# A change to a kernel

A Trainium2 kernel in raw Bass. Each change is traced through the code before it is run; then its result is given, and at the end why.

## The inputs

The reference program's inputs, by name, type and shape:

~~~text
x: float32 [32, 32, 256]
cond_2048: float32 [32, 256]
L0_cond_W_ih: float32 [256, 768]
L0_cond_W_hh: float32 [256, 768]
L0_cond_b_ih: float32 [768]
L0_cond_b_hh: float32 [768]
L0_attn_Wq: float32 [2048, 256]
L0_attn_Wk: float32 [2048, 256]
L0_attn_Wv: float32 [2048, 256]
L0_attn_Wo: float32 [256, 2048]
L0_attn_bo: float32 [256]
L0_cond2_b: float32 [256]
L0_ffn_router_w: float32 [8, 256]
L0_ffn_w1: float32 [8, 256, 128]
L0_ffn_w2: float32 [8, 256, 128]
L0_ffn_w3: float32 [8, 128, 256]
~~~

## The kernel

This version passes the check below. Parts that the changes do not touch are left out, as marked.

~~~python
from contextlib import ExitStack
import concourse.bass as bass
from concourse import mybir
F32 = mybir.dt.float32
F16 = mybir.dt.float16
U32 = mybir.dt.uint32
ALU = mybir.AluOpType
ACT = mybir.ActivationFunctionType
AX = mybir.AxisListType
P = 128
BATCH, STEPS, DIM = 32, 32, 256
TOKENS = BATCH * STEPS
KC = DIM // P
HEADS, HEAD_DIM = 32, 64
HALF = HEAD_DIM // 2
PER_GROUP = P // HALF
GROUPS = HEADS // PER_GROUP
CB = 4
CW = DIM // CB
TILE_B = P // STEPS
TILES = TOKENS // P
BH = BATCH // 2
TH = TOKENS // 2
TILES_H = TILES // 2
HP = PER_GROUP // 2
VW = PER_GROUP * HEAD_DIM
EXPERTS, FF = 8, 128
CH_GROUPS = DIM // CB
QUARTERS = 4
QB = BATCH // QUARTERS
QT = TOKENS // QUARTERS
QTILES = QT // P
SPLIT = 256.0
QK_COLS = KC * 2 * DIM
V_COLS = KC * VW
WO_COLS = HP * DIM
W1_COLS = EXPERTS * KC * FF
W3_COLS = EXPERTS * DIM
RW_COLS = KC * EXPERTS
W1_AT, W2_AT, W3_AT = 0, W1_COLS, 2 * W1_COLS
QK_AT = W3_AT + W3_COLS
QK1_AT = QK_AT + QK_COLS
V_AT = QK1_AT + QK_COLS
WO_AT = V_AT + V_COLS
RW_AT = WO_AT + WO_COLS
SPLIT_COLS = RW_AT + RW_COLS
A_LOOPS = STEPS // 2
SPLIT_STEP = SPLIT_COLS // A_LOOPS
assert SPLIT_STEP * A_LOOPS == SPLIT_COLS
ROT = 6
TAB_MASK = ROT * STEPS
TAB_IDENT = TAB_MASK + STEPS
TAB_IOTA = TAB_IDENT + P
TAB_COLS = TAB_IOTA + EXPERTS
def block_kernel(nc: bass.Bass, x_t, h0, w_ih, w_hh, gate_bias, w_first, w_qk, w_v, w_o, bo, tables, w_conv, conv_b, out):
    ctx = ExitStack()
    with ctx:
        def sb(name, shape, dt=F32):
            return ctx.enter_context(nc.sbuf_tensor(name, shape, dt))
        def pb(name, shape):
            return ctx.enter_context(nc.psum_tensor(name, shape, F32))
        def sem(name):
            return ctx.enter_context(nc.semaphore(name))
        ps_s = pb("ps_s", [P, 2, 512])
        ps_qk = pb("ps_qk", [P, 4, 512])
        ps_o = pb("ps_o", [P, 2, 512])
        xT = sb("xT", [P, KC, STEPS + 2, BATCH])
        x2 = sb("x2", [P, KC, BATCH, STEPS])
        hs_hi = sb("hs_hi", [P, KC, BATCH, STEPS], F16)
        hs_lo = sb("hs_lo", [P, KC, BATCH, STEPS], F16)
        w_gru = sb("w_gru", [P, 2, KC, CB, 3 * CW])
        wih, whh = w_gru[:, 0], w_gru[:, 1]
        bias_raw = sb("bias_raw", [P, CB, 4 * CW])
        bias16 = sb("bias16", [P, CB, 4 * CW], F16)
        ones16 = sb("ones16", [P, BATCH], F16)
        x_now = sb("x_now", [P, 2, KC, BATCH])
        state = sb("state", [P, CW])
        stateT = sb("stateT", [P, 2, KC, BATCH])
        rz = sb("rz", [P, 2 * CW])
        cand = sb("cand", [P, 3, CW])
        blend = sb("blend", [P, 4, CW])
        arena = sb("arena", [P, SPLIT_COLS])
        w_hi = sb("w_hi", [P, SPLIT_COLS], F16)
        w_lo = sb("w_lo", [P, SPLIT_COLS], F16)
        split_by = sb("split_by", [P, 1])
# ... lines 86 to 91 left out
        k_bd = sb("k_bd", [P, 2, BATCH, PER_GROUP, STEPS])
# ... lines 93 to 129 left out
        iota = tab[:, TAB_IOTA:TAB_IOTA + EXPERTS]
        def qk_w(w, at, pair, k):
            a = at + (k * 2 + pair) * DIM
            return w[:, a:a + DIM]
        def v_w(w, k):
            return w[:, V_AT + k * VW:V_AT + (k + 1) * VW]
        def over(table, n):
            return table.rearrange("p (o t) -> p o t", o=1).broadcast_to([P, n, STEPS])
        gru_loaded = sem("gru_loaded")
        bias_loaded = sem("bias_loaded")
        first_loaded = sem("first_loaded")
        consts_loaded = sem("consts_loaded")
        qk_loaded = sem("qk_loaded")
        v_loaded = sem("v_loaded")
# ... lines 144 to 146 left out
        k_diag_zeroed = sem("k_diag_zeroed")
        pool_set = sem("pool_set")
        x_ready = sem("x_ready")
        x_projected = sem("x_projected")
        gates_ready = sem("gates_ready")
        rz_ready = sem("rz_ready")
        reset_done = sem("reset_done")
        cand_summed = sem("cand_summed")
        cand_ready = sem("cand_ready")
        z_ready = sem("z_ready")
        blend_ready = sem("blend_ready")
        state_new = sem("state_new")
        state_ready = sem("state_ready")
        hs_hi_saved = sem("hs_hi_saved")
        hs_saved = sem("hs_saved")
        w_scaled = sem("w_scaled")
        w_headed = sem("w_headed")
        w_split = sem("w_split")
        x2_updated = sem("x2_updated")
        qk_projected = sem("qk_projected")
# ... lines 167 to 217 left out
        block = ctx.enter_context(nc.Block())
        @block.sync
        def _(sp):
            sp.dma_start(xT[:, :, 0:STEPS, :], x_t).then_inc(gru_loaded, 16)
            sp.dma_start(wih[:, :, :, :], w_ih).then_inc(gru_loaded, 16)
            sp.dma_start(state[:, :], h0).then_inc(gru_loaded, 16)
            sp.dma_start(whh[:, :, :, :], w_hh).then_inc(gru_loaded, 16)
            sp.dma_start(tab[:, :], tables).then_inc(consts_loaded, 16)
            sp.dma_start(conv_bs[:, :], conv_b).then_inc(consts_loaded, 16)
            sp.dma_start(bo_s[:, :], bo).then_inc(consts_loaded, 16)
            sp.dma_start(arena[:, :], w_first).then_inc(first_loaded, 16)
            def load(raw, w, at, loaded):
                sp.dma_start(raw[:, :], w[bass.ds(at, 1)].rearrange("o p c -> p (o c)")).then_inc(loaded, 16)
            load(raw_qk, w_qk, 0, qk_loaded)
            load(raw_v, w_v, 0, v_loaded)
            load(raw_o, w_o, 0, o_loaded)
            sp.wait_ge(gates_ready, STEPS)
            sp.dma_start(conv_raw, w_conv).then_inc(conv_loaded, 16)
            with sp.Fori(1, GROUPS - 2) as j:
                sp.wait_ge(qk_w_ready, j)
                load(raw_qk, w_qk, j, qk_loaded)
                sp.wait_ge(v_w_ready, j)
                load(raw_v, w_v, j, v_loaded)
                sp.wait_ge(o_w_ready, j + 1)
                load(raw_o, w_o, j, o_loaded)
            sp.wait_ge(v_w_ready, GROUPS - 2)
            load(raw_v, w_v, GROUPS - 2, v_loaded)
            sp.wait_ge(o_w_ready, GROUPS - 1)
            load(raw_o, w_o, GROUPS - 2, o_loaded)
            with sp.Fori(0, QUARTERS) as n:
                sp.wait_ge(combined, n * EXPERTS + EXPERTS)
                sp.dma_start(out[bass.ds(n, 1)].rearrange("o q p c -> p (o q) c"), out_f[:, bass.ds(n * QTILES, QTILES), :])\
                    .then_inc(stored, 16)
            sp.wait_ge(stored, 16 * QUARTERS)
        @block.tensor
        def _(pe):
            def three(ps, a_hi, a_lo, b_hi, b_lo, first, last):
                pe.matmul(ps, a_lo, b_hi, start=first, stop=False)
                pe.matmul(ps, a_hi, b_lo, start=False, stop=False)
                return pe.matmul(ps, a_hi, b_hi, start=False, stop=last)
            def gru_step(t, u):
                for c in range(CB):
                    pe.matmul(ps_o[BATCH * c:BATCH * (c + 1), u, 0:4 * CW], ones16[:, :], bias16[:, c, :],
                              start=True, stop=False, skip_group_check=True)
                pe.wait_ge(x_ready, t + 1)
                for k in range(KC):
                    for c in range(CB):
                        mm = pe.matmul(ps_o[BATCH * c:BATCH * (c + 1), u, 0:3 * CW], x_now[:, u, k, :], wih[:, k, c, :],
                                       start=False, stop=False, skip_group_check=True)
                mm.then_inc(x_projected, 1)
                pe.wait_ge(state_ready, t + 1)
                for k in range(KC):
                    for c in range(CB):
                        mm = pe.matmul(ps_o[BATCH * c:BATCH * (c + 1), u, CW:4 * CW], stateT[:, 1 - u, k, :],
                                       whh[:, k, c, :], start=False, stop=(k == KC - 1), skip_group_check=True)
                mm.then_inc(gates_ready, 1)
            pe.wait_ge(gru_loaded, 64)
            pe.wait_ge(bias_ready, 3)
            with pe.Fori(0, A_LOOPS) as i:
                for u in range(2):
                    gru_step(i * 2 + u, u)
            def project_qk(j, half):
                at = QK1_AT if isinstance(j, int) and j == 1 else QK_AT
                for pair in range(2):
                    if half == 1 or (isinstance(j, int) and j == 1):
                        pe.wait_ge(qk_products, j * 4 + (2 * half + pair - 1))
                    for part in range(2):
                        for k in range(KC):
                            cols = slice(part * P, part * P + P)
                            mm = three(ps_qk[:, 2 * pair + part, :],
                                       qk_w(w_hi, at, pair, k)[:, cols], qk_w(w_lo, at, pair, k)[:, cols],
                                       hs_hi[:, k, half * BH:(half + 1) * BH, :], hs_lo[:, k, half * BH:(half + 1) * BH, :],
                                       k == 0, k == KC - 1)
                    mm.then_inc(qk_projected, 1)
            def project_v(j):
                for n in range(TILES // 2):
                    if n >= 2:
                        pe.wait_ge(v_ready, j * 4 + (n - 1))
                    elif not (isinstance(j, int) and j == 0):
                        pe.wait_ge(o_split, j * 4 + (n - 1))
                    for h in range(2):
                        tile = 2 * n + h
                        seqs = slice(tile * TILE_B, (tile + 1) * TILE_B)
                        for k in range(KC):
                            mm = three(ps_o[:, n % 2, h * VW:(h + 1) * VW],
                                       hs_hi[:, k, seqs, :], hs_lo[:, k, seqs, :],
                                       v_w(w_hi, k), v_w(w_lo, k), k == 0, k == KC - 1)
                    mm.then_inc(v_projected, 1)
            def score(g, half):
                pe.wait_ge(k_spread, g * 2 + (half + 1))
                pe.wait_ge(qk_rotated, g * 4 + (2 * half + 2))
                for tile in range(TILES_H):
                    for part in range(2):
                        for b in range(TILE_B):
                            seq = half * BH + tile * TILE_B + b
                            mm = pe.matmul(ps_s[STEPS * b:STEPS * (b + 1), half, tile * P:(tile + 1) * P],
                                           q_s[:, part, seq, :], k_bd[:, part, seq, :, :],
                                           start=(part == 0), stop=(part == 1), skip_group_check=True)
                mm.then_inc(scored, 1)
# ... lines 317 to 342 left out
            def group(g, scores=True, projections=True):
# ... lines 344 to 359 left out
                if projections:
                    project_qk(g + 2, 1)
            pe.wait_ge(w_split, A_LOOPS)
            pe.wait_ge(hs_saved, STEPS + 2)
            project_qk(0, 0)
            project_v(0)
            project_qk(0, 1)
            score(0, 0)
# ... lines 368 to 374 left out
            def turn_residual(tiles):
                for tile in tiles:
                    bank = (ps_s, ps_o)[tile // TILES_H]
                    at = tile % TILES_H * DIM
                    for m in range(KC):
                        a, b = divmod(at + m * P, 512)
                        mm = pe.matmul(bank[:, a, b:b + P], x2[:, m, tile * TILE_B:(tile + 1) * TILE_B, :], ident,
                                       start=True, stop=True)
                mm.then_inc(residual_turned, 1)
            def convolve(m):
                pe.wait_ge(x_split, m + 1)
# ... lines 386 to 392 left out
            def expand(n, e):
                for i, at in enumerate((W1_AT, W2_AT)):
                    for k in range(KC):
                        a = at + (e * KC + k) * FF
                        mm = three(ps_s[:, e % 2, i * QT:(i + 1) * QT], w_hi[:, a:a + FF], w_lo[:, a:a + FF],
                                   y_hi[:, k, bass.ds(n * QT, QT)], y_lo[:, k, bass.ds(n * QT, QT)], k == 0, k == KC - 1)
                mm.then_inc(expanded, 1)
# ... lines 400 to 441 left out
        def _(act):
            act.wait_ge(bias_zeroed, 1)
            for row in (0, 32):
                act.dma_start(bias_raw[row:row + 2, :, :], gate_bias).then_inc(bias_loaded, 16)
            nc.scalar.preload_act_table(ACT.Exp)
            act.wait_ge(gru_loaded, 64)
            act.wait_ge(consts_loaded, 48)
            with act.Fori(0, A_LOOPS) as i:
                for u in range(2):
                    t = i * 2 + u
                    act.wait_ge(gates_ready, t + 1)
                    nc.scalar.activation(rz[:, :], ps_o[:, u, CW:3 * CW], ACT.Tanh, scale=0.5).then_inc(rz_ready, 1)
                    act.wait_ge(cand_summed, t + 1)
                    nc.scalar.activation(cand[:, 2, :], cand[:, 1, :], ACT.Tanh).then_inc(cand_ready, 1)
            for m in range(KC):
                nc.scalar.activation(x2[:, m, :, :], xT[:, m, 0:STEPS, :].rearrange("p t b -> p b t"), ACT.Identity,
                                     bias=bo_s[:, m:m + 1]).then_inc(x2_updated, 2)
            def spread_k(j, half, heads):
                act.wait_ge(qk_rotated, j * 4 + (2 * half + 2))
                for h in heads:
                    rows = slice(HALF * h, HALF * (h + 1))
# ... lines 463 to 466 left out
            def exponent(g, half):
                act.wait_ge(shifted, g * 2 + (half + 1))
                nc.scalar.activation(prob[:, half, :, :], soft[:, half, :, :], ACT.Exp).then_inc(exp_ready, 1)
            def head_o(g, n):
                act.wait_ge(attended, g * 4 + (n + 1))
                half, hp = n // 2, n % 2
                nc.scalar.copy(o_hi[:, hp, half * TH:(half + 1) * TH], ps_o[:, hp, :]).then_inc(o_headed, 1)
            def take_v(j):
                for n in range(TILES // 2):
                    act.wait_ge(v_projected, j * 4 + (n + 1))
                    nc.scalar.copy(v_s[:, 2 * n:2 * n + 2, :], ps_o[:, n % 2, :]).then_inc(v_ready, 1)
# ... lines 478 to 516 left out
            def silu(n, e, first):
                act.wait_ge(expanded, n * EXPERTS + (e + 1))
                if not (first and e < 2):
                    act.wait_ge(hidden_ready, n * EXPERTS + (e - 1))
                nc.scalar.activation(gate_f[:, e % 2, :], ps_s[:, e % 2, 0:QT], ACT.Silu, scale=1.0 / SPLIT)\
                    .then_inc(silu_ready, 1)
            def head_hidden(n, e, first):
                act.wait_ge(hidden_ready, n * EXPERTS + (e + 1))
                if not (first and e < 2):
                    act.wait_ge(contracted, n * EXPERTS + (e - 1))
                nc.scalar.copy(hid_hi[:, e % 2, :], hid_f[:, e % 2, :]).then_inc(hidden_headed, 1)
            def quarter(n, first=False):
                for e in range(EXPERTS):
                    if first and e == 2:
                        act.wait_ge(margin_ready, 1)
                        nc.scalar.activation(route[:, :, 1:2], route[:, :, 0:1], ACT.Tanh, scale=0.5 / SPLIT)\
                            .then_inc(odds_ready, 1)
# ... lines 534 to 539 left out
        def _(dve):
            nc.vector.memset(bias_raw[:, :, :], 0.0).then_inc(bias_zeroed, 1)
            nc.vector.memset(ones16[:, :], 1.0).then_inc(bias_ready, 1)
            nc.vector.memset(k_bd[:, 0, :, :, :], 0.0).then_inc(k_diag_zeroed, 1)
            nc.vector.memset(k_bd[:, 1, :, :, :], 0.0).then_inc(k_diag_zeroed, 1)
            dve.wait_ge(bias_loaded, 32)
            nc.vector.tensor_copy(bias16[:, :, :], bias_raw[:, :, :]).then_inc(bias_ready, 1)
            dve.wait_ge(bias_ready, 2)
            nc.vector.tensor_tensor(bias16[32:64, :, :], bias_raw[32:64, :, :], bias16[32:64, :, :], ALU.subtract)\
                .then_inc(bias_ready, 1)
            dve.wait_ge(gru_loaded, 64)
            nc.vector.transpose(stateT[:, 1, :, :].rearrange("p e b -> p (e b)"), state[:, :]).then_inc(state_ready, 1)
            with dve.Fori(0, A_LOOPS) as i:
                for u in range(2):
                    t = i * 2 + u
                    r, z = rz[:, 0:CW], rz[:, CW:2 * CW]
                    dve.wait_ge(rz_ready, t + 1)
                    nc.vector.scalar_tensor_tensor(cand[:, 0, :], r, 1.0, ps_o[:, u, 3 * CW:4 * CW], ALU.add, ALU.mult)\
                        .then_inc(reset_done, 1)
                    nc.vector.tensor_scalar(blend[:, 0, :], z, -0.5, 0.5, ALU.mult, ALU.add)
                    dve.wait_ge(reset_done, t + 1)
                    nc.vector.scalar_tensor_tensor(cand[:, 1, :], cand[:, 0, :], 0.5, ps_o[:, u, 0:CW], ALU.mult, ALU.add)\
                        .then_inc(cand_summed, 1)
                    nc.vector.tensor_scalar(blend[:, 1, :], z, 0.5, 0.5, ALU.mult, ALU.add).then_inc(z_ready, 1)
                    dve.wait_ge(z_ready, t + 1)
                    nc.vector.tensor_tensor(blend[:, 2, :], blend[:, 1, :], state[:, :], ALU.mult).then_inc(blend_ready, 1)
                    dve.wait_ge(cand_ready, t + 1)
                    nc.vector.tensor_tensor(blend[:, 3, :], cand[:, 2, :], blend[:, 0, :], ALU.mult).then_inc(blend_ready, 1)
                    dve.wait_ge(blend_ready, t * 2 + 2)
                    nc.vector.tensor_tensor(state[:, :], blend[:, 3, :], blend[:, 2, :], ALU.add).then_inc(state_new, 1)
                    dve.wait_ge(hs_saved, t + 1)
                    dve.wait_ge(state_new, t + 1)
                    nc.vector.transpose(stateT[:, u, :, :].rearrange("p e b -> p (e b)"), state[:, :]).then_inc(state_ready, 1)
            def rotate(j, half, pair):
                n = 2 * half + pair
                dve.wait_ge(qk_projected, j * 4 + (n + 1))
                if isinstance(j, int) and j == 0:
                    if n >= 2:
                        dve.wait_ge(qk_rotated, n - 1)
                else:
                    dve.wait_ge(qk_rotated, j * 4 + (n - 1))
                cos, sin, neg = rot[3 * pair:3 * pair + 3]
                src = ps_qk[:, 2 * pair:2 * pair + 2, :].rearrange("p a (b t) -> p a b t", b=BH)
                into = prods[:, pair, :, :].rearrange("p n (a b t) -> p n a b t", a=2, b=BH)
                nc.vector.tensor_tensor(into[:, 0].rearrange("p a b t -> p (a b) t"), src.rearrange("p a b t -> p (a b) t"),
                                        over(cos, 2 * BH), ALU.mult)
                nc.vector.tensor_tensor(into[:, 1, 0], src[:, 1], over(neg, BH), ALU.mult)
                nc.vector.tensor_tensor(into[:, 1, 1], src[:, 0], over(sin, BH), ALU.mult).then_inc(qk_products, 1)
            rows = TILES_H * PER_GROUP
            def wide(a, half):
                return stats[:, half, a, :].rearrange("p (r o) -> p r o", o=1).broadcast_to([P, rows, STEPS])
            def softmax_front(g, half):
                dve.wait_ge(scored, g * 2 + (half + 1))
                nc.vector.tensor_tensor(soft[:, half, :, :], ps_s[:, half, :].rearrange("p (r t) -> p r t", t=STEPS),
                                        over(mask, rows), ALU.add).then_inc(masked, 1)
                dve.wait_ge(masked, g * 2 + (half + 1))
                nc.vector.tensor_reduce(stats[:, half, 0, :], soft[:, half, :, :], AX.X, ALU.max).then_inc(max_ready, 1)
                dve.wait_ge(max_ready, g * 2 + (half + 1))
                nc.vector.tensor_tensor(soft[:, half, :, :], soft[:, half, :, :], wide(0, half), ALU.subtract)\
                    .then_inc(shifted, 1)
            dve.wait_ge(pool_set, 1)
            def softmax_back(g, half):
                dve.wait_ge(exp_ready, g * 2 + (half + 1))
                nc.vector.tensor_reduce(stats[:, half, 1, :], prob[:, half, :, :], AX.X, ALU.add).then_inc(sum_ready, 1)
                dve.wait_ge(sum_ready, g * 2 + (half + 1))
                nc.vector.reciprocal(stats[:, half, 2, :], stats[:, half, 1, :]).then_inc(rsum_ready, 1)
                dve.wait_ge(rsum_ready, g * 2 + (half + 1))
                nc.vector.tensor_tensor(soft[:, half, :, :], prob[:, half, :, :], wide(2, half), ALU.mult)\
                    .then_inc(prob_ready, 1)
                dve.wait_ge(prob_ready, g * 2 + (half + 1))
                for b in range(TILE_B):
                    part = slice(STEPS * b, STEPS * (b + 1))
                    last = nc.vector.transpose(p_bd[part, half, :, STEPS * b:STEPS * (b + 1)], soft[part, half, :, :])
                last.then_inc(prob_turned, 1)
            def tail_o(g, n):
                half, hp = n // 2, n % 2
                dve.wait_ge(o_headed, g * 4 + (n + 1))
                cols = slice(half * TH, (half + 1) * TH)
                nc.vector.tensor_tensor(o_lo[:, hp, cols], ps_o[:, hp, :], o_hi[:, hp, cols], ALU.subtract)\
                    .then_inc(o_split, 1)
            def add_o(g, n):
                half, m = n // 2, n % 2
                dve.wait_ge(o_projected, g * 4 + (n + 1))
                part = x2[:, m, half * BH:(half + 1) * BH, :].rearrange("p b t -> p (b t)")
                nc.vector.scalar_tensor_tensor(part, ps_qk[:, 2 * m + half, :], 1.0 / (SPLIT * SPLIT), part,
                                               ALU.mult, ALU.add).then_inc(x2_updated, 1)
            def spread_conv(blocks):
                for c in blocks:
                    rows = slice(STEPS * c, STEPS * (c + 1))
                    nc.vector.tensor_copy(conv_bd[rows, :, c], conv_w[rows, :, :, :]).then_inc(conv_bd_ready, 1)
            def group(g, scores=True, projections=True):
                tail_o(g, 0)
# ... lines 632 to 636 left out
                if not scores:
                    spread_conv(range(1, CB))
                    return
                softmax_back(g + 1, 0)
                dve.wait_ge(x2_updated, g * 4 + 4)
                for n in range(4):
                    add_o(g, n)
                softmax_front(g + 1, 1)
                if projections:
# ... lines 646 to 652 left out
                    rotate(g + 2, 1, 0)
                    rotate(g + 2, 1, 1)
            dve.wait_ge(consts_loaded, 48)
            for half in range(2):
                for pair in range(2):
                    rotate(0, half, pair)
            softmax_front(0, 0)
# ... lines 660 to 670 left out
            def turn_x(m):
                dve.wait_ge(x2_updated, 4 * GROUPS + 3 + m)
                nc.vector.transpose(x_turned_f[:, m].rearrange("p b c -> p (b c)"), x2[:, m, :, :].rearrange("p b t -> p (b t)"))\
                    .then_inc(x_turned, 1)
            def tail_x(m):
                dve.wait_ge(x_headed, m + 1)
                nc.vector.tensor_tensor(xc_lo[:, m, :].rearrange("p (c b) -> p b c", b=BATCH), x_turned_f[:, m],
                                        xc_hi[:, m, :].rearrange("p (c b) -> p b c", b=BATCH), ALU.subtract)\
                    .then_inc(x_split, 1)
            def turn_y(m):
                dve.wait_ge(convolved, m + 1)
                nc.vector.transpose(y_turned_f[:, m], ps_qk[:, 2 * m:2 * m + 2, :].rearrange("p a (c b) -> p b (a c)", b=BATCH))\
                    .then_inc(y_turned, 1)
            def tail_y(m):
                dve.wait_ge(y_headed, m + 1)
                nc.vector.scalar_tensor_tensor(y_lo[:, m, :], y_turned_f[:, m].rearrange("p b t -> p (b t)"),
                                               conv_bs[:, m:m + 1], y_hi[:, m, :], ALU.add, ALU.subtract).then_inc(y_split, 1)
# ... lines 688 to 717 left out
                def every_expert(a):
                    return a.rearrange("p q (s o) -> p q s o", o=1).broadcast_to([P, TILES, 2, EXPERTS])
# ... lines 720 to 729 left out
            def hidden(n, e, first):
                dve.wait_ge(silu_ready, n * EXPERTS + (e + 1))
                if not (first and e < 2):
                    dve.wait_ge(hidden_split, n * EXPERTS + (e - 1))
                nc.vector.scalar_tensor_tensor(hid_f[:, e % 2, :], ps_s[:, e % 2, QT:2 * QT], 1.0 / SPLIT,
                                               gate_f[:, e % 2, :], ALU.mult, ALU.mult).then_inc(hidden_ready, 1)
            def tail_hidden(n, e):
                dve.wait_ge(hidden_headed, n * EXPERTS + (e + 1))
                nc.vector.tensor_tensor(hid_lo[:, e % 2, :], hid_f[:, e % 2, :], hid_hi[:, e % 2, :], ALU.subtract)\
                    .then_inc(hidden_split, 1)
# ... lines 740 to 767 left out
        def _(pool):
            nc.gpsimd.memset(split_by[:, :], SPLIT).then_inc(hs_saved, 2)
            nc.gpsimd.memset(xT[:, :, STEPS:STEPS + 2, :], 0.0).then_inc(o_w_ready, 1)
            nc.gpsimd.memset(p_bd[:, :, :, :], 0.0).then_inc(pool_set, 1)
            pool.wait_ge(pool_set, 1)
            pool.wait_ge(gru_loaded, 64)
            for u in range(2):
                nc.gpsimd.tensor_copy(x_now[:, u, :, :], xT[:, :, u, :]).then_inc(x_ready, 1)
            pool.wait_ge(first_loaded, 16)
            with pool.Fori(0, A_LOOPS) as i:
                cols = bass.ds(i * SPLIT_STEP, SPLIT_STEP)
                for u in range(2):
                    t = i * 2 + u
                    now = bass.ds(t, 1)
                    pool.wait_ge(x_projected, t + 1)
                    nc.gpsimd.tensor_copy(x_now[:, u, :, :], xT[:, :, bass.ds(t + 2, 1), :].rearrange("p k o b -> p k (o b)"))\
                        .then_inc(x_ready, 1)
                    pool.wait_ge(state_ready, t + 2)
                    hi = hs_hi[:, :, :, now].rearrange("p k b o -> p k (b o)")
                    lo = hs_lo[:, :, :, now].rearrange("p k b o -> p k (b o)")
                    nc.gpsimd.tensor_copy(hi, stateT[:, u, :, :]).then_inc(hs_hi_saved, 1)
                    if u == 0:
                        nc.gpsimd.tensor_tensor(arena[:, cols], arena[:, cols],
                                                split_by[:, 0:1].broadcast_to([P, SPLIT_STEP]), ALU.mult).then_inc(w_scaled, 1)
                    pool.wait_ge(hs_hi_saved, t + 1)
                    nc.gpsimd.tensor_tensor(lo, stateT[:, u, :, :], hi, ALU.subtract).then_inc(hs_saved, 1)
                    if u == 0:
                        pool.wait_ge(w_scaled, i + 1)
                        nc.gpsimd.tensor_copy(w_hi[:, cols], arena[:, cols]).then_inc(w_headed, 1)
                    else:
                        pool.wait_ge(w_headed, i + 1)
                        nc.gpsimd.tensor_tensor(w_lo[:, cols], arena[:, cols], w_hi[:, cols], ALU.subtract)\
                            .then_inc(w_split, 1)
            def add_products(j, half, pair):
                n = 2 * half + pair
                pool.wait_ge(qk_products, j * 4 + (n + 1))
                into = (q_s, k_s)[pair][:, :, half * BH:(half + 1) * BH, :].rearrange("p a b t -> p a (b t)")
                both = prods[:, pair, :, :].rearrange("p n (a c) -> p n a c", a=2)
                nc.gpsimd.tensor_tensor(into, both[:, 0], both[:, 1], ALU.add).then_inc(qk_rotated, 1)
            def split_weights(raw, at, order, ready):
                cols = raw.shape[1]
                head, tail = w_hi[:, at:at + cols], w_lo[:, at:at + cols]
                by = split_by[:, 0:1].broadcast_to([P, cols])
                nc.gpsimd.tensor_tensor(head, raw[:, :], by, ALU.mult).then_inc(w_headed, 1)
                pool.wait_ge(w_headed, order)
                nc.gpsimd.tensor_tensor(raw[:, :], raw[:, :], by, ALU.mult).then_inc(w_scaled, 1)
                pool.wait_ge(w_scaled, order)
                nc.gpsimd.tensor_tensor(tail, raw[:, :], head, ALU.subtract).then_inc(ready, 1)
            def products(j, half):
                for pair in range(2):
                    add_products(j, half, pair)
# ... lines 819 to 845 left out
def _tables(np):
# ... lines 847 to 850 left out
    for pair, scale in enumerate((HEAD_DIM ** -0.5 / SPLIT, 1.0 / SPLIT)):
        for n, table in enumerate((cos, sin, -sin)):
            at = (3 * pair + n) * STEPS
            t[:, at:at + STEPS] = np.tile(table * np.float32(scale), (P // HALF, 1))
# ... lines 855 to 859 left out
def kernel(**inputs):
# ... lines 861 to 864 left out
    con = np.ascontiguousarray
    x_t = con(a["x"].transpose(2, 1, 0).reshape(KC, P, STEPS, BATCH).transpose(1, 0, 2, 3))
    h0 = con(a["cond_2048"].reshape(BATCH, CB, CW).transpose(1, 0, 2).reshape(P, CW))
    w_ih = con(a["L0_cond_W_ih"].reshape(KC, P, 3, CB, CW).transpose(1, 0, 3, 2, 4)[:, :, :, [2, 0, 1]]
               .reshape(P, KC, CB, 3 * CW))
    def state_rows(w):
        return w.reshape(CB, KC, 32, -1).transpose(0, 2, 1, 3).reshape(P, KC, -1)
    w_hh = con(state_rows(a["L0_cond_W_hh"]).reshape(P, KC, 3, CB, CW).transpose(0, 1, 3, 2, 4)
               .reshape(P, KC, CB, 3 * CW))
    bi, bh = (a[n].reshape(3, CB, CW) for n in ("L0_cond_b_ih", "L0_cond_b_hh"))
    gate_bias = np.zeros((2, CB, 4 * CW), np.float32)
    for n, g in enumerate((2, 0, 1)):
        gate_bias[0, :, n * CW:(n + 1) * CW] = bi[g]
    for n, g in enumerate((0, 1, 2)):
        gate_bias[1, :, (n + 1) * CW:(n + 2) * CW] = bh[g]
    def rotary_rows(w):
        return w.reshape(GROUPS, PER_GROUP, 2, HALF, DIM).transpose(0, 2, 1, 3, 4).reshape(GROUPS, DIM, DIM)
    def row_chunks(w):
        return con(np.stack([state_rows(m.T) for m in w]).reshape(GROUPS, P, -1))
    w_qk = row_chunks(np.concatenate([rotary_rows(a["L0_attn_Wq"]), rotary_rows(a["L0_attn_Wk"])], 1))
    w_v = row_chunks(a["L0_attn_Wv"].reshape(GROUPS, VW, DIM))
    w_o = con(a["L0_attn_Wo"].T.reshape(GROUPS, HP, P, DIM).transpose(0, 2, 1, 3).reshape(GROUPS, P, WO_COLS))
    def up(w):
        return w.reshape(EXPERTS, KC, P, FF).transpose(2, 0, 1, 3).reshape(P, W1_COLS)
    w_first = con(np.concatenate([
        up(a["L0_ffn_w1"]), up(a["L0_ffn_w2"]), a["L0_ffn_w3"].transpose(1, 0, 2).reshape(P, W3_COLS),
        w_qk[0], w_qk[1], w_v[0], w_o[0], a["L0_ffn_router_w"].T.reshape(KC, P, EXPERTS).transpose(1, 0, 2).reshape(P, RW_COLS)], 1))
    padded = np.zeros((DIM, 2 * STEPS - 1), np.float32)
    padded[:, STEPS - 1:] = a["cond_2048"].T[:, ::-1]
    w_conv = np.stack([padded[:, STEPS - 1 - s:2 * STEPS - 1 - s] for s in range(STEPS)])
# ... lines 895 to 903 left out
    args = [nc.dram_tensor(f"{n}_dram", v.shape, mybir.dt.from_np(v.dtype), kind="ExternalInput").ap()
            for n, v in arrays.items()]
    out = nc.dram_tensor("out_dram", (QUARTERS, QTILES, P, DIM), F32, kind="ExternalOutput").ap()
# ... lines 907 to 910 left out
~~~

## The check

Each version is built for the chip and then run in the instruction-level simulator with its race detector on. The run must end, and the outputs must be finite and agree with the reference within bounds. A version can fail by a data race, a semaphore race, a deadlock, NaN or inf, wrong values, a read of memory that it has not written, or a refusal by the build. The simulator fills memory that was never written with NaN and refuses most reads of bytes that still belong to an earlier tile.

## Change 1, to the kernel above

~~~diff
--- before.py
+++ after.py
@@ -37,16 +37,21 @@
 W1_COLS = EXPERTS * KC * FF
 W3_COLS = EXPERTS * DIM
 RW_COLS = KC * EXPERTS
-W1_AT, W2_AT, W3_AT = 0, W1_COLS, 2 * W1_COLS
-QK_AT = W3_AT + W3_COLS
+QK_AT = 0
 QK1_AT = QK_AT + QK_COLS
 V_AT = QK1_AT + QK_COLS
 WO_AT = V_AT + V_COLS
 RW_AT = WO_AT + WO_COLS
-SPLIT_COLS = RW_AT + RW_COLS
+W1_AT = RW_AT + RW_COLS
+W2_AT = W1_AT + W1_COLS
+W3_AT = W2_AT + W1_COLS
+SPLIT_COLS = W3_AT + W3_COLS
 A_LOOPS = STEPS // 2
+A_HALF = A_LOOPS // 2
 SPLIT_STEP = SPLIT_COLS // A_LOOPS
 assert SPLIT_STEP * A_LOOPS == SPLIT_COLS
+CHUNK = STEPS // A_HALF
+X_FIRST = 8
 ROT = 6
 TAB_MASK = ROT * STEPS
 TAB_IDENT = TAB_MASK + STEPS
@@ -76,9 +81,10 @@
         x_now = sb("x_now", [P, 2, KC, BATCH])
         state = sb("state", [P, CW])
         stateT = sb("stateT", [P, 2, KC, BATCH])
-        rz = sb("rz", [P, 2 * CW])
+        reset = sb("reset", [P, CW])
+        update = sb("update", [P, CW])
         cand = sb("cand", [P, 3, CW])
-        blend = sb("blend", [P, 4, CW])
+        blend = sb("blend", [P, 3, CW])
         arena = sb("arena", [P, SPLIT_COLS])
         w_hi = sb("w_hi", [P, SPLIT_COLS], F16)
         w_lo = sb("w_lo", [P, SPLIT_COLS], F16)
@@ -137,7 +143,8 @@
             return table.rearrange("p (o t) -> p o t", o=1).broadcast_to([P, n, STEPS])
         gru_loaded = sem("gru_loaded")
         bias_loaded = sem("bias_loaded")
-        first_loaded = sem("first_loaded")
+        x_loaded = sem("x_loaded")
+        first_loaded = [sem(f"first_loaded{part}") for part in range(2)]
         consts_loaded = sem("consts_loaded")
         qk_loaded = sem("qk_loaded")
         v_loaded = sem("v_loaded")
@@ -148,12 +155,13 @@
         pool_set = sem("pool_set")
         x_ready = sem("x_ready")
         x_projected = sem("x_projected")
-        gates_ready = sem("gates_ready")
-        rz_ready = sem("rz_ready")
+        reset_gates = sem("reset_gates")
+        update_gates = sem("update_gates")
+        reset_ready = sem("reset_ready")
+        update_ready = sem("update_ready")
         reset_done = sem("reset_done")
         cand_summed = sem("cand_summed")
         cand_ready = sem("cand_ready")
-        z_ready = sem("z_ready")
         blend_ready = sem("blend_ready")
         state_new = sem("state_new")
         state_ready = sem("state_ready")
@@ -218,20 +226,23 @@
         block = ctx.enter_context(nc.Block())
         @block.sync
         def _(sp):
-            sp.dma_start(xT[:, :, 0:STEPS, :], x_t).then_inc(gru_loaded, 16)
-            sp.dma_start(wih[:, :, :, :], w_ih).then_inc(gru_loaded, 16)
             sp.dma_start(state[:, :], h0).then_inc(gru_loaded, 16)
-            sp.dma_start(whh[:, :, :, :], w_hh).then_inc(gru_loaded, 16)
+            sp.dma_start(xT[:, :, 0:X_FIRST, :], x_t[:, :, 0:X_FIRST, :]).then_inc(gru_loaded, 16)
+            sp.dma_start(wih, w_ih).then_inc(gru_loaded, 16)
+            sp.dma_start(whh, w_hh).then_inc(gru_loaded, 16)
+            sp.dma_start(xT[:, :, X_FIRST:STEPS, :], x_t[:, :, X_FIRST:STEPS, :]).then_inc(x_loaded, 16)
+            for part in range(2):
+                cols = slice(part * A_HALF * SPLIT_STEP, (part + 1) * A_HALF * SPLIT_STEP)
+                sp.dma_start(arena[:, cols], w_first[:, cols]).then_inc(first_loaded[part], 16)
             sp.dma_start(tab[:, :], tables).then_inc(consts_loaded, 16)
             sp.dma_start(conv_bs[:, :], conv_b).then_inc(consts_loaded, 16)
             sp.dma_start(bo_s[:, :], bo).then_inc(consts_loaded, 16)
-            sp.dma_start(arena[:, :], w_first).then_inc(first_loaded, 16)
             def load(raw, w, at, loaded):
                 sp.dma_start(raw[:, :], w[bass.ds(at, 1)].rearrange("o p c -> p (o c)")).then_inc(loaded, 16)
             load(raw_qk, w_qk, 0, qk_loaded)
             load(raw_v, w_v, 0, v_loaded)
             load(raw_o, w_o, 0, o_loaded)
-            sp.wait_ge(gates_ready, STEPS)
+            sp.wait_ge(update_gates, STEPS)
             sp.dma_start(conv_raw, w_conv).then_inc(conv_loaded, 16)
             with sp.Fori(1, GROUPS - 2) as j:
                 sp.wait_ge(qk_w_ready, j)
@@ -257,25 +268,50 @@
                 return pe.matmul(ps, a_hi, b_hi, start=False, stop=last)
             def gru_step(t, u):
                 for c in range(CB):
-                    pe.matmul(ps_o[BATCH * c:BATCH * (c + 1), u, 0:4 * CW], ones16[:, :], bias16[:, c, :],
+                    rows = slice(BATCH * c, BATCH * (c + 1))
+                    pe.matmul(ps_o[rows, u, 0:3 * CW], ones16[:, :], bias16[:, c, 0:3 * CW],
+                              start=True, stop=False, skip_group_check=True)
+                    pe.matmul(ps_s[rows, u, 0:CW], ones16[:, :], bias16[:, c, 3 * CW:4 * CW],
                               start=True, stop=False, skip_group_check=True)
                 pe.wait_ge(x_ready, t + 1)
-                for k in range(KC):
-                    for c in range(CB):
-                        mm = pe.matmul(ps_o[BATCH * c:BATCH * (c + 1), u, 0:3 * CW], x_now[:, u, k, :], wih[:, k, c, :],
-                                       start=False, stop=False, skip_group_check=True)
+                for bank, cols, w_cols in ((ps_o, slice(0, 2 * CW), slice(0, 2 * CW)), (ps_s, slice(0, CW), slice(2 * CW, 3 * CW))):
+                    for k in range(KC):
+                        for c in range(CB):
+                            mm = pe.matmul(bank[BATCH * c:BATCH * (c + 1), u, cols], x_now[:, u, k, :], wih[:, k, c, w_cols],
+                                           start=False, stop=False, skip_group_check=True)
                 mm.then_inc(x_projected, 1)
                 pe.wait_ge(state_ready, t + 1)
-                for k in range(KC):
-                    for c in range(CB):
-                        mm = pe.matmul(ps_o[BATCH * c:BATCH * (c + 1), u, CW:4 * CW], stateT[:, 1 - u, k, :],
-                                       whh[:, k, c, :], start=False, stop=(k == KC - 1), skip_group_check=True)
-                mm.then_inc(gates_ready, 1)
+                for bank, cols, w_cols, ready in ((ps_o, slice(CW, 3 * CW), slice(0, 2 * CW), reset_gates),
+                                                  (ps_s, slice(0, CW), slice(2 * CW, 3 * CW), update_gates)):
+                    for k in range(KC):
+                        for c in range(CB):
+                            mm = pe.matmul(bank[BATCH * c:BATCH * (c + 1), u, cols], stateT[:, 1 - u, k, :],
+                                           whh[:, k, c, w_cols], start=False, stop=(k == KC - 1), skip_group_check=True)
+                    mm.then_inc(ready, 1)
+            def project_chunk(chunk, pair):
+                steps = bass.ds(chunk * CHUNK, CHUNK)
+                pe.wait_ge(hs_saved, chunk * CHUNK + (CHUNK + 2))
+                for part in range(2):
+                    cols = slice(part * P, part * P + P)
+                    for k in range(KC):
+                        mm = three(ps_qk[:, 2 * pair + part, :].rearrange("p (b t) -> p b t", b=BH)[:, :, steps],
+                                   qk_w(w_hi, QK_AT, pair, k)[:, cols], qk_w(w_lo, QK_AT, pair, k)[:, cols],
+                                   hs_hi[:, k, 0:BH, steps], hs_lo[:, k, 0:BH, steps], k == 0, k == KC - 1)
+                return mm
             pe.wait_ge(gru_loaded, 64)
             pe.wait_ge(bias_ready, 3)
-            with pe.Fori(0, A_LOOPS) as i:
+            with pe.Fori(0, A_HALF) as i:
                 for u in range(2):
                     gru_step(i * 2 + u, u)
+            pe.wait_ge(w_split, A_HALF)
+            with pe.Fori(0, A_HALF - 1) as i:
+                for u in range(2):
+                    gru_step(i * 2 + (STEPS // 2 + u), u)
+                    project_chunk(i, u)
+            for u in range(2):
+                gru_step(STEPS - 2 + u, u)
+            for pair in range(2):
+                project_chunk(A_HALF - 1, pair).then_inc(qk_projected, 1)
             def project_qk(j, half):
                 at = QK1_AT if isinstance(j, int) and j == 1 else QK_AT
                 for pair in range(2):
@@ -361,7 +397,6 @@
                     project_qk(g + 2, 1)
             pe.wait_ge(w_split, A_LOOPS)
             pe.wait_ge(hs_saved, STEPS + 2)
-            project_qk(0, 0)
             project_v(0)
             project_qk(0, 1)
             score(0, 0)
@@ -445,14 +480,28 @@
                 act.dma_start(bias_raw[row:row + 2, :, :], gate_bias).then_inc(bias_loaded, 16)
             nc.scalar.preload_act_table(ACT.Exp)
             act.wait_ge(gru_loaded, 64)
+            for u in range(2):
+                nc.scalar.copy(x_now[:, u, :, :], xT[:, :, u, :]).then_inc(x_ready, 1)
+            for part in range(2):
+                with act.Fori(part * A_HALF, (part + 1) * A_HALF) as i:
+                    for u in range(2):
+                        t = i * 2 + u
+                        act.wait_ge(reset_gates, t + 1)
+                        nc.scalar.activation(reset[:, :], ps_o[:, u, CW:2 * CW], ACT.Tanh, scale=0.5).then_inc(reset_ready, 1)
+                        act.wait_ge(update_gates, t + 1)
+                        nc.scalar.activation(update[:, :], ps_s[:, u, 0:CW], ACT.Tanh, scale=0.5).then_inc(update_ready, 1)
+                        act.wait_ge(cand_summed, t + 1)
+                        nc.scalar.activation(cand[:, 2, :], cand[:, 1, :], ACT.Tanh).then_inc(cand_ready, 1)
+                        if u == 0:
+                            act.wait_ge(x_loaded, 16)
+                        act.wait_ge(x_projected, t + 1)
+                        nc.scalar.copy(x_now[:, u, :, :], xT[:, :, bass.ds(t + 2, 1), :].rearrange("p k o b -> p k (o b)"))\
+                            .then_inc(x_ready, 1)
+                        if u == 1:
+                            cols = bass.ds(i * SPLIT_STEP, SPLIT_STEP)
+                            act.wait_ge(first_loaded[part], 16)
+                            nc.scalar.activation(w_hi[:, cols], arena[:, cols], ACT.Copy, scale=SPLIT).then_inc(w_headed, 1)
             act.wait_ge(consts_loaded, 48)
-            with act.Fori(0, A_LOOPS) as i:
-                for u in range(2):
-                    t = i * 2 + u
-                    act.wait_ge(gates_ready, t + 1)
-                    nc.scalar.activation(rz[:, :], ps_o[:, u, CW:3 * CW], ACT.Tanh, scale=0.5).then_inc(rz_ready, 1)
-                    act.wait_ge(cand_summed, t + 1)
-                    nc.scalar.activation(cand[:, 2, :], cand[:, 1, :], ACT.Tanh).then_inc(cand_ready, 1)
             for m in range(KC):
                 nc.scalar.activation(x2[:, m, :, :], xT[:, m, 0:STEPS, :].rearrange("p t b -> p b t"), ACT.Identity,
                                      bias=bo_s[:, m:m + 1]).then_inc(x2_updated, 2)
@@ -540,8 +589,6 @@
         def _(dve):
             nc.vector.memset(bias_raw[:, :, :], 0.0).then_inc(bias_zeroed, 1)
             nc.vector.memset(ones16[:, :], 1.0).then_inc(bias_ready, 1)
-            nc.vector.memset(k_bd[:, 0, :, :, :], 0.0).then_inc(k_diag_zeroed, 1)
-            nc.vector.memset(k_bd[:, 1, :, :, :], 0.0).then_inc(k_diag_zeroed, 1)
             dve.wait_ge(bias_loaded, 32)
             nc.vector.tensor_copy(bias16[:, :, :], bias_raw[:, :, :]).then_inc(bias_ready, 1)
             dve.wait_ge(bias_ready, 2)
@@ -552,21 +599,22 @@
             with dve.Fori(0, A_LOOPS) as i:
                 for u in range(2):
                     t = i * 2 + u
-                    r, z = rz[:, 0:CW], rz[:, CW:2 * CW]
-                    dve.wait_ge(rz_ready, t + 1)
-                    nc.vector.scalar_tensor_tensor(cand[:, 0, :], r, 1.0, ps_o[:, u, 3 * CW:4 * CW], ALU.add, ALU.mult)\
+                    dve.wait_ge(reset_ready, t + 1)
+                    nc.vector.scalar_tensor_tensor(cand[:, 0, :], reset[:, :], 1.0, ps_o[:, u, 2 * CW:3 * CW], ALU.add, ALU.mult)\
                         .then_inc(reset_done, 1)
-                    nc.vector.tensor_scalar(blend[:, 0, :], z, -0.5, 0.5, ALU.mult, ALU.add)
                     dve.wait_ge(reset_done, t + 1)
                     nc.vector.scalar_tensor_tensor(cand[:, 1, :], cand[:, 0, :], 0.5, ps_o[:, u, 0:CW], ALU.mult, ALU.add)\
                         .then_inc(cand_summed, 1)
-                    nc.vector.tensor_scalar(blend[:, 1, :], z, 0.5, 0.5, ALU.mult, ALU.add).then_inc(z_ready, 1)
-                    dve.wait_ge(z_ready, t + 1)
-                    nc.vector.tensor_tensor(blend[:, 2, :], blend[:, 1, :], state[:, :], ALU.mult).then_inc(blend_ready, 1)
+                    dve.wait_ge(update_ready, t + 1)
+                    nc.vector.scalar_tensor_tensor(blend[:, 0, :], update[:, :], 1.0, state[:, :], ALU.add, ALU.mult)\
+                        .then_inc(blend_ready, 1)
+                    nc.vector.tensor_scalar(blend[:, 1, :], update[:, :], -0.5, 0.5, ALU.mult, ALU.add).then_inc(blend_ready, 1)
                     dve.wait_ge(cand_ready, t + 1)
-                    nc.vector.tensor_tensor(blend[:, 3, :], cand[:, 2, :], blend[:, 0, :], ALU.mult).then_inc(blend_ready, 1)
-                    dve.wait_ge(blend_ready, t * 2 + 2)
-                    nc.vector.tensor_tensor(state[:, :], blend[:, 3, :], blend[:, 2, :], ALU.add).then_inc(state_new, 1)
+                    dve.wait_ge(blend_ready, t * 3 + 2)
+                    nc.vector.tensor_tensor(blend[:, 2, :], cand[:, 2, :], blend[:, 1, :], ALU.mult).then_inc(blend_ready, 1)
+                    dve.wait_ge(blend_ready, t * 3 + 3)
+                    nc.vector.scalar_tensor_tensor(state[:, :], blend[:, 0, :], 0.5, blend[:, 2, :], ALU.mult, ALU.add)\
+                        .then_inc(state_new, 1)
                     dve.wait_ge(hs_saved, t + 1)
                     dve.wait_ge(state_new, t + 1)
                     nc.vector.transpose(stateT[:, u, :, :].rearrange("p e b -> p (e b)"), state[:, :]).then_inc(state_ready, 1)
@@ -598,7 +646,7 @@
                 nc.vector.tensor_tensor(soft[:, half, :, :], soft[:, half, :, :], wide(0, half), ALU.subtract)\
                     .then_inc(shifted, 1)
             dve.wait_ge(pool_set, 1)
-            def softmax_back(g, half):
+            def normalize(g, half):
                 dve.wait_ge(exp_ready, g * 2 + (half + 1))
                 nc.vector.tensor_reduce(stats[:, half, 1, :], prob[:, half, :, :], AX.X, ALU.add).then_inc(sum_ready, 1)
                 dve.wait_ge(sum_ready, g * 2 + (half + 1))
@@ -606,11 +654,15 @@
                 dve.wait_ge(rsum_ready, g * 2 + (half + 1))
                 nc.vector.tensor_tensor(soft[:, half, :, :], prob[:, half, :, :], wide(2, half), ALU.mult)\
                     .then_inc(prob_ready, 1)
+            def turn_probs(g, half):
                 dve.wait_ge(prob_ready, g * 2 + (half + 1))
                 for b in range(TILE_B):
                     part = slice(STEPS * b, STEPS * (b + 1))
                     last = nc.vector.transpose(p_bd[part, half, :, STEPS * b:STEPS * (b + 1)], soft[part, half, :, :])
                 last.then_inc(prob_turned, 1)
+            def softmax_back(g, half):
+                normalize(g, half)
+                turn_probs(g, half)
             def tail_o(g, n):
                 half, hp = n // 2, n % 2
                 dve.wait_ge(o_headed, g * 4 + (n + 1))
@@ -637,9 +689,11 @@
                 if not scores:
                     spread_conv(range(1, CB))
                     return
-                softmax_back(g + 1, 0)
+                normalize(g + 1, 0)
                 dve.wait_ge(x2_updated, g * 4 + 4)
-                for n in range(4):
+                add_o(g, 0)
+                turn_probs(g + 1, 0)
+                for n in range(1, 4):
                     add_o(g, n)
                 softmax_front(g + 1, 1)
                 if projections:
@@ -653,6 +707,7 @@
                     rotate(g + 2, 1, 0)
                     rotate(g + 2, 1, 1)
             dve.wait_ge(consts_loaded, 48)
+            dve.wait_ge(w_split, A_LOOPS)
             for half in range(2):
                 for pair in range(2):
                     rotate(0, half, pair)
@@ -769,35 +824,26 @@
             nc.gpsimd.memset(split_by[:, :], SPLIT).then_inc(hs_saved, 2)
             nc.gpsimd.memset(xT[:, :, STEPS:STEPS + 2, :], 0.0).then_inc(o_w_ready, 1)
             nc.gpsimd.memset(p_bd[:, :, :, :], 0.0).then_inc(pool_set, 1)
-            pool.wait_ge(pool_set, 1)
-            pool.wait_ge(gru_loaded, 64)
-            for u in range(2):
-                nc.gpsimd.tensor_copy(x_now[:, u, :, :], xT[:, :, u, :]).then_inc(x_ready, 1)
-            pool.wait_ge(first_loaded, 16)
-            with pool.Fori(0, A_LOOPS) as i:
-                cols = bass.ds(i * SPLIT_STEP, SPLIT_STEP)
-                for u in range(2):
-                    t = i * 2 + u
-                    now = bass.ds(t, 1)
-                    pool.wait_ge(x_projected, t + 1)
-                    nc.gpsimd.tensor_copy(x_now[:, u, :, :], xT[:, :, bass.ds(t + 2, 1), :].rearrange("p k o b -> p k (o b)"))\
-                        .then_inc(x_ready, 1)
-                    pool.wait_ge(state_ready, t + 2)
-                    hi = hs_hi[:, :, :, now].rearrange("p k b o -> p k (b o)")
-                    lo = hs_lo[:, :, :, now].rearrange("p k b o -> p k (b o)")
-                    nc.gpsimd.tensor_copy(hi, stateT[:, u, :, :]).then_inc(hs_hi_saved, 1)
-                    if u == 0:
-                        nc.gpsimd.tensor_tensor(arena[:, cols], arena[:, cols],
-                                                split_by[:, 0:1].broadcast_to([P, SPLIT_STEP]), ALU.mult).then_inc(w_scaled, 1)
-                    pool.wait_ge(hs_hi_saved, t + 1)
-                    nc.gpsimd.tensor_tensor(lo, stateT[:, u, :, :], hi, ALU.subtract).then_inc(hs_saved, 1)
-                    if u == 0:
-                        pool.wait_ge(w_scaled, i + 1)
-                        nc.gpsimd.tensor_copy(w_hi[:, cols], arena[:, cols]).then_inc(w_headed, 1)
-                    else:
-                        pool.wait_ge(w_headed, i + 1)
-                        nc.gpsimd.tensor_tensor(w_lo[:, cols], arena[:, cols], w_hi[:, cols], ALU.subtract)\
-                            .then_inc(w_split, 1)
+            for part in range(2):
+                nc.gpsimd.memset(k_bd[:, part, :, :, :], 0.0).then_inc(k_diag_zeroed, 1)
+            pool.wait_ge(k_diag_zeroed, 2)
+            for part in range(2):
+                with pool.Fori(part * A_HALF, (part + 1) * A_HALF) as i:
+                    cols = bass.ds(i * SPLIT_STEP, SPLIT_STEP)
+                    for u in range(2):
+                        t = i * 2 + u
+                        now = bass.ds(t, 1)
+                        pool.wait_ge(state_ready, t + 2)
+                        hi = hs_hi[:, :, :, now].rearrange("p k b o -> p k (b o)")
+                        lo = hs_lo[:, :, :, now].rearrange("p k b o -> p k (b o)")
+                        nc.gpsimd.tensor_copy(hi, stateT[:, u, :, :]).then_inc(hs_hi_saved, 1)
+                        pool.wait_ge(hs_hi_saved, t + 1)
+                        nc.gpsimd.tensor_tensor(lo, stateT[:, u, :, :], hi, ALU.subtract).then_inc(hs_saved, 1)
+                    pool.wait_ge(w_headed, i + 1)
+                    nc.gpsimd.tensor_tensor(arena[:, cols], arena[:, cols],
+                                            split_by[:, 0:1].broadcast_to([P, SPLIT_STEP]), ALU.mult).then_inc(w_scaled, 1)
+                    pool.wait_ge(w_scaled, i + 1)
+                    nc.gpsimd.tensor_tensor(w_lo[:, cols], arena[:, cols], w_hi[:, cols], ALU.subtract).then_inc(w_split, 1)
             def add_products(j, half, pair):
                 n = 2 * half + pair
                 pool.wait_ge(qk_products, j * 4 + (n + 1))
@@ -869,14 +915,14 @@
                .reshape(P, KC, CB, 3 * CW))
     def state_rows(w):
         return w.reshape(CB, KC, 32, -1).transpose(0, 2, 1, 3).reshape(P, KC, -1)
-    w_hh = con(state_rows(a["L0_cond_W_hh"]).reshape(P, KC, 3, CB, CW).transpose(0, 1, 3, 2, 4)
+    w_hh = con(state_rows(a["L0_cond_W_hh"]).reshape(P, KC, 3, CB, CW).transpose(0, 1, 3, 2, 4)[:, :, :, [0, 2, 1]]
                .reshape(P, KC, CB, 3 * CW))
     bi, bh = (a[n].reshape(3, CB, CW) for n in ("L0_cond_b_ih", "L0_cond_b_hh"))
     gate_bias = np.zeros((2, CB, 4 * CW), np.float32)
-    for n, g in enumerate((2, 0, 1)):
+    for n, g in ((0, 2), (1, 0), (3, 1)):
         gate_bias[0, :, n * CW:(n + 1) * CW] = bi[g]
-    for n, g in enumerate((0, 1, 2)):
-        gate_bias[1, :, (n + 1) * CW:(n + 2) * CW] = bh[g]
+    for n, g in ((1, 0), (2, 2), (3, 1)):
+        gate_bias[1, :, n * CW:(n + 1) * CW] = bh[g]
     def rotary_rows(w):
         return w.reshape(GROUPS, PER_GROUP, 2, HALF, DIM).transpose(0, 2, 1, 3, 4).reshape(GROUPS, DIM, DIM)
     def row_chunks(w):
@@ -887,8 +933,8 @@
     def up(w):
         return w.reshape(EXPERTS, KC, P, FF).transpose(2, 0, 1, 3).reshape(P, W1_COLS)
     w_first = con(np.concatenate([
-        up(a["L0_ffn_w1"]), up(a["L0_ffn_w2"]), a["L0_ffn_w3"].transpose(1, 0, 2).reshape(P, W3_COLS),
-        w_qk[0], w_qk[1], w_v[0], w_o[0], a["L0_ffn_router_w"].T.reshape(KC, P, EXPERTS).transpose(1, 0, 2).reshape(P, RW_COLS)], 1))
+        w_qk[0], w_qk[1], w_v[0], w_o[0], a["L0_ffn_router_w"].T.reshape(KC, P, EXPERTS).transpose(1, 0, 2).reshape(P, RW_COLS),
+        up(a["L0_ffn_w1"]), up(a["L0_ffn_w2"]), a["L0_ffn_w3"].transpose(1, 0, 2).reshape(P, W3_COLS)], 1))
     padded = np.zeros((DIM, 2 * STEPS - 1), np.float32)
     padded[:, STEPS - 1:] = a["cond_2048"].T[:, ::-1]
     w_conv = np.stack([padded[:, STEPS - 1 - s:2 * STEPS - 1 - s] for s in range(STEPS)])
~~~

### Trace

1. Hunks in order.
- Constants: weight blocks reordered with QK at 0; `A_HALF`, `CHUNK`, `X_FIRST` added.
- Buffers: `rz` becomes `reset` and `update`; `blend` has 3 slots.
- Semaphores: `x_loaded`, two `first_loaded`, `reset_gates`, `update_gates`, `reset_ready` and `update_ready` arrive; `gates_ready`, `rz_ready` and `z_ready` go.
- SP: xT and arena loads are split; the conv load waits on `update_gates`.
- PE: the z gate moves to ps_s; `project_chunk` fills ps_qk during the recurrence and replaces `project_qk(0, 0)`.
- ACT: two tanh calls, the `x_now` copies, and `w_hi`.
- DVE: k_bd memsets leave; new blend algebra; `normalize`/`turn_probs` split around `add_o(g, 0)`; a `w_split` wait.
- Pool: k_bd memsets arrive; x copies and `w_hi` leave.
- Host: gate, bias and `w_first` orders.

2. Constants. QK_COLS = 2·2·256 = 1024, V = 512, WO = 2·256 = 512, RW = 16, and W1, W2, W3 = 2048 each. The sum is 2048+512+512+16+6144 = 9232 = 16·577, so the assert holds. `w_first` concatenates qk0, qk1, v, o, router, w1, w2, w3, which is the offset order. A_HALF = 8, CHUNK = 4. Net space falls by CW floats, and three semaphores are added.

3. Gate columns. `w_ih` order is n, r, z. ps_o receives n in 0:64 and r in 64:128; ps_s receives z. `w_hh` is now r, n, z, so `slice(CW, 3 * CW)` receives r in 64:128 and hidden n in 128:192, and ps_s z. Biases: slot 0 is bi[n], slot 1 bi[r]+bh[r], slot 2 bh[n], slot 3 both z. DVE reads hidden n at 2CW:3CW and input n at 0:CW. All agree.

4. Algebra. z = 0.5(tanh+1). blend0 = (tanh+1)·state, blend1 = 0.5−0.5·tanh = 1−z, blend2 = cand·blend1, and the state is 0.5·blend0+blend2. `blend_ready` gains 3 per step: at t=0 the waits are 2 and 3, at t=16 50 and 51, at t=31 95 and 96. `update` is overwritten only after `update_gates` t+2, which follows `state_ready` t+2, hence both reads.

5. Are the PSUM bits right? Each bias matmul has `start=True` in its own quadrant of ps_o[u] and of ps_s[u], and the rest add without start. The Trainium skill's PSUM page makes the clear per bank and quadrant, so ps_o and ps_s do not disturb one another. Correct.

6. Bank collisions. After `reset_gates` PE writes ps_s[u] while ACT reads ps_o[u]: different banks. ACT reads ps_s[u] while DVE reads ps_o[u]; DVE's read began after `reset_ready`, when ACT had finished there. PE then writes ps_qk and the u'=1−u banks. Step t+2 reuses bank u after PE waited `state_ready` t+2 in step t+1, which follows DVE's and ACT's reads of step t. For the last step, `project_v(0)` and `score(0, 0)` follow `pe.wait_ge(hs_saved, STEPS + 2)`, and Pool's last save follows `state_ready` 33. Closed.

7. x feed. `gru_loaded` still counts four DMAs = 64, now state, xT steps 0..7, wih and whh. ACT copies steps 0 and 1 (`x_ready` 2). At t=0 it waits `x_loaded` 16 and `x_projected` 1 and copies step 2; at t=15 step 17; at t=30 and 31 steps 32 and 33. Who orders Pool's memset of those two columns now that Pool does not copy? Pool waits `k_diag_zeroed` 2 from later memsets; each core works its share in order, so completion of the later one covers the earlier. `hs_saved` 3 comes after that, DVE at t=2 waits for it, then `state_ready`, PE, `x_projected` and ACT follow. Ordered. x2's later read of xT stands behind `x_loaded` in ACT's own waits.

8. Weight split. ACT waits `first_loaded[part]`, writes w_hi with `ACT.Copy, scale=SPLIT`; an ACTIVATE takes func(scale·in+bias), per the ScalarE page of the Trainium skill. Pool waits `w_headed` i+1, scales arena in place, waits `w_scaled` i+1, and writes w_lo. ACT's read of arena precedes Pool's overwrite. All three counters end at 16, as before, so `order` in `split_weights` keeps its base, and Pool has met `w_headed` 16 before adding its own increments.

9. `project_chunk` operands. `w_split` 8 covers columns 0..4615, and QK block 0 needs 0..1023. `hs_saved` starts at 2: chunk 0 waits 6 (steps 0..3), chunk 3 waits 18, chunk 7 waits 34. Output is 16 sequences × 4 steps at columns b·32+t, matching the old whole-bank layout. Each chunk opens with start, closes with stop, and touches a bank no other group holds open; the clear leaves earlier chunks' data alone. The loop's i runs 0..6 with both pairs; chunk 7 follows with the `qk_projected` increments 1 and 2. MATMULs complete in order, so these cover all chunks.

10. Concurrent hs access: Pool writes step 16 and later while PE reads steps 0..3. The elements are disjoint, though interleaved. The old xT memset beside the xT load had the same interleaving.

11. Deadlock in the recurrence? PE at i=6, u=0 has issued step 28 and waits `hs_saved` 30, saves through step 27. Pool there needs `state_ready` 29 (DVE step 27) and ACT's `w_headed` 13 from t=25. Neither needs PE past step 28. PE's wait for `w_split` 8 needs ACT through t=15 and Pool's i=7 with `state_ready` 17, all from steps already issued. DVE's `hs_saved` t+1 needs Pool only through t−2. No cycle.

12. First rotations. DVE waits `w_split` 16, which keeps an order the removed `project_qk(0, 0)` used to inherit from PE's wait. `project_qk(0, 1)` waits `qk_products` 1 and 2, so banks are read before overwrite.

13. k_bd zeroing by Pool still gives two increments; the consumer, `spread_k`, is partly left out. The conv load waits for the last matmul reading whh. Aliases in lines 93 to 129 are left out.

14. DVE `group`: `add_o(g, 0)` now precedes `turn_probs(g + 1, 0)`. Could PE need `prob_turned` of g+1 before emitting `o_projected` 4g+1? PE's `group` and `attend` are partly left out. DVE opens group g with `tail_o(g, 0)`, so attention for g+1 is consumed by the next group's first tail, and all `add_o(g, n)` fall inside this group. That makes a cycle unlikely, without closing it. soft[:, 0] is untouched between the two halves.

15. Weighing. No printed line yields a fault. The riskiest new access is PE reading hs and w during the recurrence, closed by `pe.wait_ge(hs_saved, chunk * CHUNK + (CHUNK + 2))` and `pe.wait_ge(w_split, A_HALF)`. The residual risk is the unseen PE order in step 14 and unseen aliases. The forecast is that the version passes.

Verdict before the run: it passes the check (chance of passing: 80 in 100).

### Result

The version passed the check.

## Why change 1 passed

A near version failed with a data race:

~~~text
PsumBankConflict: PSUM bank conflict (core 0): Activation READ(ps_o) and the earlier PE WRITE(ps_o) both use PSUM bank 6, partitions 0-31, and nothing orders them: the earlier instruction is PE instruction #25 and engine Activation is only synchronized with PE instructions through #20.
Prior Instruction I-161 :  PE Matmult out=[dt.float32@ps_o_set+64:[[1024, 32], [1, 64]]] in=[dt.float32@w_gru_set+2432:[[3072, 128], [1, 64]], dt.float32@stateT_set+96:[[128, 128], [1, 32]]] start_tensor_calc=False stop_tensor_calc=True tile_size=(128, 32) tile_position=(0, 0) 
[cut]
~~~

From that version to this one (the hunks that bear on the fault; 5 others are left out):

~~~diff
--- before.py
+++ after.py
@@ -269,18 +269,22 @@
             def gru_step(t, u):
                 for c in range(CB):
-                    pe.matmul(ps_o[BATCH * c:BATCH * (c + 1), u, 0:4 * CW], ones16[:, :], bias16[:, c, :],
+                    rows = slice(BATCH * c, BATCH * (c + 1))
+                    pe.matmul(ps_o[rows, u, 0:3 * CW], ones16[:, :], bias16[:, c, 0:3 * CW],
+                              start=True, stop=False, skip_group_check=True)
+                    pe.matmul(ps_s[rows, u, 0:CW], ones16[:, :], bias16[:, c, 3 * CW:4 * CW],
                               start=True, stop=False, skip_group_check=True)
                 pe.wait_ge(x_ready, t + 1)
-                for k in range(KC):
-                    for c in range(CB):
-                        mm = pe.matmul(ps_o[BATCH * c:BATCH * (c + 1), u, 0:3 * CW], x_now[:, u, k, :], wih[:, k, c, :],
-                                       start=False, stop=False, skip_group_check=True)
+                for bank, cols, w_cols in ((ps_o, slice(0, 2 * CW), slice(0, 2 * CW)), (ps_s, slice(0, CW), slice(2 * CW, 3 * CW))):
+                    for k in range(KC):
+                        for c in range(CB):
+                            mm = pe.matmul(bank[BATCH * c:BATCH * (c + 1), u, cols], x_now[:, u, k, :], wih[:, k, c, w_cols],
+                                           start=False, stop=False, skip_group_check=True)
                 mm.then_inc(x_projected, 1)
                 pe.wait_ge(state_ready, t + 1)
-                for cols, w_cols, ready in ((slice(2 * CW, 4 * CW), slice(0, 2 * CW), reset_gates),
-                                            (slice(CW, 2 * CW), slice(2 * CW, 3 * CW), gates_ready)):
+                for bank, cols, w_cols, ready in ((ps_o, slice(CW, 3 * CW), slice(0, 2 * CW), reset_gates),
+                                                  (ps_s, slice(0, CW), slice(2 * CW, 3 * CW), update_gates)):
                     for k in range(KC):
                         for c in range(CB):
-                            mm = pe.matmul(ps_o[BATCH * c:BATCH * (c + 1), u, cols], stateT[:, 1 - u, k, :],
+                            mm = pe.matmul(bank[BATCH * c:BATCH * (c + 1), u, cols], stateT[:, 1 - u, k, :],
                                            whh[:, k, c, w_cols], start=False, stop=(k == KC - 1), skip_group_check=True)
                     mm.then_inc(ready, 1)
@@ -484,7 +488,7 @@
                         t = i * 2 + u
                         act.wait_ge(reset_gates, t + 1)
-                        nc.scalar.activation(reset[:, :], ps_o[:, u, 2 * CW:3 * CW], ACT.Tanh, scale=0.5).then_inc(reset_ready, 1)
-                        act.wait_ge(gates_ready, t + 1)
-                        nc.scalar.activation(update[:, :], ps_o[:, u, CW:2 * CW], ACT.Tanh, scale=0.5).then_inc(update_ready, 1)
+                        nc.scalar.activation(reset[:, :], ps_o[:, u, CW:2 * CW], ACT.Tanh, scale=0.5).then_inc(reset_ready, 1)
+                        act.wait_ge(update_gates, t + 1)
+                        nc.scalar.activation(update[:, :], ps_s[:, u, 0:CW], ACT.Tanh, scale=0.5).then_inc(update_ready, 1)
                         act.wait_ge(cand_summed, t + 1)
                         nc.scalar.activation(cand[:, 2, :], cand[:, 1, :], ACT.Tanh).then_inc(cand_ready, 1)
~~~

The place most likely to break is the split gate signal. `reset_gates` now releases ScalarE while TensorE is still issuing the update-gate matmuls of the same step.

The deciding rule is the Trainium skill's PSUM page: two engines may not use one bank and 32-partition quadrant together, whichever columns they touch. The passing version keeps it by placing the update gate in another bank: `(ps_s, slice(0, CW), slice(2 * CW, 3 * CW), update_gates)`. ScalarE reads reset from `ps_o[:, u, CW:2 * CW]` meanwhile. It takes `ps_s[:, u, 0:CW]` only after `update_gates`.

The near version wrote that gate to `slice(CW, 2 * CW)` of `ps_o`, beside reset at `2 * CW:3 * CW`. Its message fits exactly. Step 0 has 4 bias, 8 input and 8 reset-and-hidden matmuls, so `reset_gates` covers PE #20. PE #25 is the update-gate matmul k = 1, c = 0: `ps_o_set+64`, and `w_gru_set+2432` = 1536 + 768 + 128. The message names bank 6, partitions 0-31, with nothing ordering the ScalarE read after it. The columns were disjoint; the bank was not.

The page describes the same collision on trn2 as a hardware error with wrong reads. No chip run of the near version is shown.

The trace in hindsight. Step 6 decided it: "After `reset_gates` PE writes ps_s[u] while ACT reads ps_o[u]: different banks." It also orders VectorE's `ps_o` reads after ScalarE's through `reset_ready`, and bank reuse through `state_ready` t+2.



Steps 12, 13 and 14 rested partly on left-out lines: what the `w_split` wait protects, what `conv_raw` overlays, who waits for `k_diag_zeroed`, and TensorE's order inside `group`. Step 14 said it did not close its cycle. The pass settles these for the simulator: no deadlock and no race was reported. It does not settle them for a chip.

To carry over. When one completion signal over a PSUM bank is split so that a reader starts earlier, check whether the matmuls still to come write that same bank and quadrant; disjoint columns are not enough, so unless a wait orders them and the reader, they need another bank or quadrant.
